# A change to a kernel

A Trainium2 kernel in raw Bass. Each change is traced through the code before it is run; then its result is given, and at the end why.

## The inputs

From the reference program:

~~~python
kernel_name = 'mk_macaron_d1_jaxref_r8_7b21a2'
_drawn_inputs = setup_inputs
def setup_inputs(seed: int=0):
    np.random.seed(seed)
    _w = jnp.asarray
    def _L0_attn_setup():
        import jax, jax.numpy as jnp
        import numpy as np
        HIDDEN = 256
        N_HEADS = 16
        N_KV_HEADS = 4
        HEAD_DIM = 128
        THETA = 10000.0
        MASK_NEG = -2.3819763e+38
        def apply_rotary_emb(x, theta=THETA):
            B, S, H, D = x.shape
            half = D // 2
            freqs = 1.0 / theta ** (jnp.arange(0, D, 2, dtype=jnp.float32) / D)
            ang = jnp.arange(S, dtype=jnp.float32)[:, None] * freqs[None, :]
            cos = jnp.cos(ang)[None, :, None, :]
            sin = jnp.sin(ang)[None, :, None, :]
            xf = x.astype(jnp.float32)
            x1, x2 = (xf[..., :half], xf[..., half:])
            real = x1 * cos - x2 * sin
            imag = x1 * sin + x2 * cos
            return jnp.concatenate([real, imag], axis=-1).astype(x.dtype)
        key = jax.random.key(seed)
        k1, k2, k3 = jax.random.split(key, 3)
        B, S = (2, 256)
        lim_qkv = 1.0 / np.sqrt(HIDDEN)
        lim_o = 1.0 / np.sqrt(N_HEADS * HEAD_DIM)
        x = jax.random.normal(k1, (B, S, HIDDEN), dtype=jnp.float32)
        Wqkv = jax.random.uniform(k2, (HIDDEN, (N_HEADS + 2 * N_KV_HEADS) * HEAD_DIM), minval=-lim_qkv, maxval=lim_qkv, dtype=jnp.float32)
        Wo = jax.random.uniform(k3, (N_HEADS * HEAD_DIM, HIDDEN), minval=-lim_o, maxval=lim_o, dtype=jnp.float32)
        return {'x': x, 'Wqkv': Wqkv, 'Wo': Wo}
    _L0_attn_in = _L0_attn_setup()
    def _L0_ffn_setup():
        import jax, jax.numpy as jnp
        import numpy as np
        B, T, D, F, E, K = (2, 128, 256, 96, 16, 2)
        key = jax.random.key(seed)
        k0, k1, k2, k3, k4 = jax.random.split(key, 5)
        scale = 0.02
        return {'x': jax.random.normal(k0, (B, T, D), dtype=jnp.float32), 'router_w': jax.random.normal(k1, (D, E), dtype=jnp.float32) * scale, 'gate_w': jax.random.normal(k2, (E, D, F), dtype=jnp.float32) * scale, 'up_w': jax.random.normal(k3, (E, D, F), dtype=jnp.float32) * scale, 'down_w': jax.random.normal(k4, (E, F, D), dtype=jnp.float32) * scale}
    _L0_ffn_in = _L0_ffn_setup()
    _d = {'L0_attn_x': _L0_attn_in['x'], 'L0_attn_Wqkv': _L0_attn_in['Wqkv'], 'L0_attn_Wo': _L0_attn_in['Wo'], 'L0_ffn_router_w': _L0_ffn_in['router_w'], 'L0_ffn_gate_w': _L0_ffn_in['gate_w'], 'L0_ffn_up_w': _L0_ffn_in['up_w'], 'L0_ffn_down_w': _L0_ffn_in['down_w']}
    _x0 = _d['L0_attn_x']
    _d['L0_attn_x'] = jax.random.normal(jax.random.fold_in(jax.random.key(seed), 1), (4, 512, 256), dtype=_x0.dtype)
    del _x0
    return _d
def setup_inputs(seed=0):
    import zlib
    import numpy as np
    out = dict(_drawn_inputs(seed))
    spreads = {}
    factors = {'L0_ffn_router_w': 8.0,
     'L0_ffn_gate_w': 7.789,
     'L0_ffn_up_w': 7.719,
     'L0_ffn_down_w': 7.69}
    for name, (base, spread) in spreads.items():
        noise = np.random.default_rng([zlib.crc32(name.encode()), seed]).standard_normal(out[name].shape)
        drawn = base * np.exp(spread * noise) if base else spread * noise
        out[name] = jnp.asarray(drawn.astype(out[name].dtype))
    for name, factor in factors.items():
        out[name] = (out[name] * factor).astype(out[name].dtype)
    return out
~~~

## The kernel

This version passes the check below. Parts that the changes do not touch are left out, as marked.

~~~python
from contextlib import ExitStack
import concourse.bass as bass
import numpy as np
from concourse import mybir
F32 = mybir.dt.float32
F32R = mybir.dt.float32r
BF16 = mybir.dt.bfloat16
I32 = mybir.dt.int32
U32 = mybir.dt.uint32
ALU = mybir.AluOpType
ACT = mybir.ActivationFunctionType
AX_X = mybir.AxisListType.X
P = 128
EPS = 1e-5
TOP = 3.4028234e38
class Pool:
    def __init__(self, z, p, n, b0, b1, tiles, halves):
        self.p, self.n, self.b0, self.b1, self.tiles, self.halves = p, n, b0, b1, tiles, halves
        self.nt = (b1 - b0) * z.T
        self.t0 = b0 * z.T
        self.nh = self.nt // 2
        self.pairs = 2 * self.nt * P
        self.tokens = n * z.N + self.t0
        self.nr = 2 * self.nt
        self.ns = self.nr + z.E - 1
        self.end = tiles + self.ns
class Sizes:
    def __init__(self, x, wqkv, wo, router, gate):
        self.B, self.S, self.D = x
        self.E, _, self.F = gate
        self.T = self.S // P
        self.K = self.D // P
# ... lines 33 to 35 left out
        self.N = self.B * self.T
# ... lines 37 to 40 left out
def build(nc, A, z):
    with ExitStack() as ctx:
        program(nc, A, z, ctx)
def program(nc, A, z, ctx):
    B, S, D, E, F, T, K, G, KV, N = z.B, z.S, z.D, z.E, z.F, z.T, z.K, z.G, z.KV, z.N
    pools = []
    for n, b0, b1 in ((0, 0, 1), (0, 1, B), (1, 0, B - 1), (1, B - 1, B)):
        before = pools[-1] if pools else None
        pools.append(Pool(z, len(pools), n, b0, b1, before.end if before else 0,
                          before.halves + before.nh if before else 0))
    MT = max(q.nt for q in pools)
    NFIRST = pools[1].end
    def sb(name, shape, dt, at=ctx):
        return at.enter_context(nc.sbuf_tensor("sb_" + name, shape, dt))
    def sem(name):
        return ctx.enter_context(nc.semaphore(name))
    with ExitStack() as own:
        wF_raw = sb("wF_raw", [P, 40, 512], F32, own)
        wA_raw = sb("wA_raw", [P, 40, 512], F32, own)
    with ExitStack() as own:
        wF_mask = sb("wF_mask", [P, 40, 1024], BF16, own)
    def routing(at, name):
        nt = MT if name == "C" else N
        return {
            "L": sb("L" + name, [P, MT * E], F32, at),
# ... lines 66 to 69 left out
            "lm": sb("lm" + name, [P, 5 if name == "C" else 7, MT], F32, at),
        }
    def placing(at, name):
        return {
            "lg": sb("lg" + name, [P, 3, MT * E], F32, at),
            "mb": sb("mb" + name, [P, 2, MT * E], BF16, at),
            "cb": sb("cb" + name, [P, 2 * P + MT * E + T * E], BF16, at),
            "ex": sb("ex" + name, [P, 7, E], F32, at),
            "exi": sb("exi" + name, [P, 2, E], I32, at),
            "pf": sb("pf" + name, [P, 2, MT], F32, at),
# ... lines 80 to 91 stand in the diff
    x = sb("x", [P, B, T, D], F32)
    xf = sb("xf", [P, K, S], F32)
    work = sb("work", [P, T * D], F32)
    ident = sb("ident", [P, P], F32)
    wgt = sb("wgt", [P, N], F32)
    pos = sb("pos", [P, 2, N], I32)
    tab = sb("tab", [P, 4], I32)
    exponent = sb("exponent", [P, N], F32)
# ... lines 100 to 104 left out
    with ExitStack() as own:
        xT = sb("xT", [P, 2, K * P], F32, own)
        sg = sb("sg", [P, 2, F], F32, own)
        hT = sb("hT", [P, 2, P], F32, own)
        O = routing(own, "O")
        O.update(placing(own, "O"))
# ... lines 111 to 113 left out
    ropeB = sb("ropeB", [P, 2, S], F32)
    cos = sb("cos", [P, S], F32)
    sin = sb("sin", [P, S], F32)
    nmax = sb("nmax", [P, 2, G], F32)
# ... lines 118 to 127 stand in the diff
    x_in = [sem(f"x_in{b}") for b in range(B)]
    w_hi = sem("w_hi")
    w_lo = sem("w_lo")
    ident_in = sem("ident_in")
# ... lines 132 to 135 left out
    out_done = sem("out_done")
# ... lines 137 to 155 left out
    first_in = [sem(f"first_in{r}") for r in range(FR)]
    second_set = sem("second_set")
    scattered = [sem(f"scattered{p}") for p in range(4)]
    xg_in = [sem(f"xg_in{r}") for r in range(XR)]
# ... lines 160 to 162 left out
    silu_done = sem("silu_done")
    h_done = sem("h_done")
    ht_ps = sem("ht_ps")
    ht_done = sem("ht_done")
# ... lines 167 to 172 stand in the diff
    a0T_done = sem("a0T_done")
    ax_hi = sem("ax_hi")
    ax_lo = sem("ax_lo")
    axn_done = sem("axn_done")
# ... lines 177 to 209 left out
    KCOL, VCOL, VALUES = G, G + 1, G + 2
# ... lines 211 to 253 left out
    def group_order(engine, g, table=None, first=False):
        out, due = [], carried.get((engine, g - 1), [])
        for item in (table or ORDER)[engine].split():
# ... lines 257 to 259 left out
            due = [(wait - 1, w) for wait, w in due]
            if what == "recip":
                out += [("ln", k, step) for step in (LN_FIRST if first else LN_AT).get(k, ())]
            if g == LN_GROUP and what in ("J", "Ja", "Jd") and n == VALUES:
                due = [(after, (what, k, -1 - kk)) for kk, after in enumerate(AX_AFTER[what])]
            out += [w for wait, w in due if wait == 0]
            due = [(wait, w) for wait, w in due if wait > 0]
        carried[engine, g] = due
        return out
    AX_AFTER = {"J": (3, 7), "Ja": (2, 5), "Jd": (2, 6)}
# ... lines 270 to 272 left out
    order = [(k, n) for g in range(KV) for w, k, n in group_order("pe", g) if w == "J"]
# ... lines 274 to 284 left out
    def counts_of(b, k, col, counts):
        return counts or [JB[i] * b + v for i, v in enumerate(task_count(k, col))]
    def values_use(g):
        if g == 0:
            return G + 2
        n = next(n for n, (k, c) in enumerate(order) if c == VALUES and k // T == g - 1)
# ... lines 291 to 326 left out
    def qkv_w(g, col, k, part):
        at = (col % 2) * D + k * P
        return wA[:, 2 * (3 * g + col // 2) + part, at:at + P]
    def wo_w(g, h, part):
        hq = G * g + h
        at = (hq % 2) * D
        return wA[:, 2 * (z.UQ + hq // 2) + part, at:at + D]
    SCALE = -float(P) ** -0.5
    def mask_slots(n):
        at = (EVEN, ODD)[n] + 3
# ... lines 337 to 345 left out
    wF_flat = wF_raw[:].rearrange("p a c -> p (a c)")
    wA_flat = wA_raw[:].rearrange("p a c -> p (a c)")
    GU_AT, DN_AT = (0, 12 * 512), (12 * 512, EVEN * 512)
    def gu_w(n, at, width):
        return (wF_flat, wA_flat)[n][:, bass.ds(at + GU_AT[n], width)]
    def dn_w(n, at, width):
        return wF_flat[0:F, bass.ds(at + DN_AT[n], width)]
# ... lines 353 to 366 stand in the diff
        return xf[:].rearrange("p k s -> p (k s)")[:, t * D:(t + 1) * D]
    ROUTE = [O, O, C, O]
    def logit_row(q, t):
        if q.p == 2:
            return ROUTE[q.p]["L"][:, t * E:(t + 1) * E]
        return ps[:, logit_bank(q, t // 2), t * E:(t + 1) * E]
    def top_value(q, t):
        return ROUTE[q.p]["lg"][:, 0, 8 * t:8 * t + 8]
    def top_index(q, t):
        return ROUTE[q.p]["lg"][:, 0, 8 * MT + 8 * t:8 * MT + 8 * t + 8].bitcast(U32)
    def value_of(q, k):
        return ROUTE[q.p]["lg"][:, 0, 0:8 * q.nt].rearrange("p (t c) -> p t c", c=8)[:, :, k]
    def index_of(q, k):
        return ROUTE[q.p]["lg"][:, 0, 8 * MT:8 * MT + 8 * q.nt].bitcast(U32).rearrange("p (t c) -> p t c", c=8)[:, :, k]
    def plane(q, i):
        return ROUTE[q.p]["lg"][:, i - 1, 0:q.nt * E].rearrange("p (e t) -> p e t", e=E)
    def per_token(q, name, i):
        return ROUTE[q.p][name][:, i, 0:q.nt]
    def row_weights(q):
        return rows_of(q)[:, :, D:D + 1].rearrange("p j o -> p (j o)")
    def gap(q, i):
        return per_token(q, "lm", (5 if q.p == 0 else 3) + i)
    def onehot(q, i):
        return ROUTE[q.p]["mb"][:, i, 0:q.nt * E]
    def router_w(q, k):
        return ROUTE[q.p]["cf"][:, k * E:(k + 1) * E]
    def rising(q):
        return ROUTE[q.p]["cf"][:, K * E:(K + 1) * E]
    def slot_index(q):
        return ROUTE[q.p]["cf"][:, (K + 1) * E:(K + 1) * E + 1]
    def upper(q):
        return ROUTE[q.p]["cb"][:, 0:P]
    def ones(q):
        return ROUTE[q.p]["cb"][:, P:2 * P]
    def resets(q):
        at = 2 * P if q.nt == MT else 2 * P + MT * E
        return ROUTE[q.p]["cb"][:, at:at + q.nt * E]
# ... lines 404 to 406 left out
    ONE_YBANK = pools[1].tiles + 21
# ... lines 408 to 420 left out
        at = t * E if q.p == 2 else (2 * h + t) * E
        return ps[:, logit_bank(q, h), at:at + P].rearrange("p (o e) -> p o e", e=E)
    def ranks_at(q):
        return ps[:, rank_bank(q), MT * E:MT * E + q.nt * E]
    def counts_at(q):
        return ps[:, rank_bank(q), 2 * MT * E:2 * MT * E + E]
# ... lines 427 to 434 left out
    def y_bank(s):
        return YBANKS[s % 2] if s >= pools[2].tiles or s < ONE_YBANK else YBANKS[0]
    def y_at(s):
        return ps[:, y_bank(s), 0:D]
    def unit(u):
        return wA[:, 2 * u], wA[:, 2 * u + 1], wA_raw[:, 2 * u + 1]
    GU_PARTS, DN_PARTS = 4, 2
# ... lines 442 to 449 left out
    def spread(items, extra, start=0.0, end=1.0):
        items = list(items)
        L = len(items)
        at = [int(L * (start + (end - start) * j / max(len(extra), 1))) for j in range(len(extra))]
        for j, (a, e) in enumerate(zip(at, extra)):
# ... lines 455 to 459 left out
    def turn_of(engine, b):
        out = []
        for g in range(1, KV + 1):
            items = group_order(engine, g, first=b == 0)
# ... lines 464 to 472 left out
            if (b, g) in GATHERS and engine == "pool":
                items = spread(items, [("gather", 0, j) for j in GATHERS[b, g]], 0.0, 0.5 if g == 1 else 1.0)
            if (b, g) == (0, 1) and engine in ("act", "dve"):
                items = spread(items, [("weights", 0, u) for u in range(LATE, z.UA)], *SPLIT_LATE[engine])
            if b == B - 2 and g == KV:
                items = third_pool(engine, g - KV, items)
                if engine == "pool":
# ... lines 480 to 486 stand in the diff
        "act": {0: [(0, 0.4, range(0, 8))], 1: [(0.13, 0.28, range(12, 16))]},
        "dve": {0: [(0.73, 0.74, range(0, 2)), (0.87, 0.89, range(2, 4)), (0.92, 0.98, range(4, 6))], 1: [(0.48, 0.86, range(12, 19))], 2: [(0.17, 0.4, range(20, 22))]},
        "pool": {2: [(0.29, 1, range(0, 8))], 3: [(0, 1, range(8, 2 * 12))]},
    }
# ... lines 491 to 510 left out
    def third_pool(engine, g, items):
        due = [(int(len(items) * (start + (end - start) * j / len(steps))), n)
               for start, end, steps in SHARES[engine].get(g, []) for j, n in enumerate(steps)]
        out, after = [], AFTER[engine].get(g, {})
        for at, (what, k, n) in enumerate(items):
            out += [("third", 0, step) for place, step in due if place == at]
            out.append((what, k, n))
            step = after.get(f"{what},{k - (g or KV) * T},{n}")
            if step is not None:
                out.append(("third", 0, step))
        return out + [("third", 0, step) for place, step in due if place >= len(items)]
# ... lines 522 to 528 left out
    def steps(n):
        first, second = pools[2 * n:2 * n + 2]
        for i in range(-2, first.ns + second.ns + 2):
            q, at = (first, i) if i < first.ns else (second, i - first.ns)
            yield q, at, first.tiles + i
    def has_tile(n, at):
        return pools[2 * n].tiles <= at < pools[2 * n + 1].end
    def pool_of(at):
        return next(q for q in pools if at < q.end)
# ... lines 538 to 543 stand in the diff
        return 16 * (s // RING + 1)
    def last_in(r, end):
        return max(s for s in range(end) if s % RING == r)
    LOAD_FROM, SPLIT_FROM, LATE = 1, 9, z.UA - 2
# ... lines 548 to 553 left out
    def pair(n, j):
        if n == 1:
            return divmod(j, 2)
        b, r = divmod(j, 2 * T)
        k, t = divmod(r, T)
        return b * T + t, k
    def gathers_of(q):
# ... lines 561 to 567 stand in the diff
    NORMS += [C["rs"][:, :, 0:T], O["rs"][:, :, 0:T]]
    NORMS = list(enumerate(NORMS))
    chain = {"n": 0, "norms": 0}
    block = ctx.enter_context(nc.Block())
    def gate_up_weights(engine, n):
        width = E * z.GU // GU_PARTS
        for i in range(GU_PARTS):
            engine.dma_start((wF_flat, wA_flat)[n][:, GU_AT[n] + i * width:GU_AT[n] + (i + 1) * width],
                             A["wgu"][:, i * width:(i + 1) * width]).then_inc(w_in[n], 16)
    def down_weights(engine, n):
        width = E * D // DN_PARTS
        for i in range(DN_PARTS):
            engine.dma_start(wF_flat[0:F, DN_AT[n] + i * width:DN_AT[n] + (i + 1) * width],
                             A["wdn"][:, i * width:(i + 1) * width]).then_inc(w_in[n], 16)
    @block.sync
    def _(sp):
        def router_constants(q):
            sp.dma_start(ROUTE[q.p]["cf"][:], A["cf"]).then_inc(cf_in, 16)
        def rank_constants(q):
            sp.dma_start(ROUTE[q.p]["cb"][:], A["cb"]).then_inc(cb_in, 16)
        def load_tile(q, s):
            at = q.tiles + s
            if s == 0:
                sp.wait_ge(tab_done, q.p + 1)
            e = nc.values_load(tab[s:s + 1, q.p:q.p + 1], engines=[mybir.EngineType.SP], min_val=max(s - q.nr + 1, 0),
                               max_val=min(s, E - 1),
                               skip_runtime_bounds_check_because="an expert's first visit comes after its number of visits")
            if s == 0:
                sp.wait_ge(scattered[q.p], 16 * q.nt * (1 if q.n == 0 else 2))
            if at >= XR:
                sp.wait_ge(y_evac, at - XR + 1)
            sp.dma_start(tile_at(q, at), xs[q.p][bass.ds(e * -P + s * P, P), :]).then_inc(xg_in[at % XR], 16)
        def store_tile(q, s):
# ... lines 601 to 606 stand in the diff
            loads = [(first, s) for s in range(first.ns)] + [(second, s) for s in range(second.ns)]
            out = 0
# ... lines 609 to 620 stand in the diff
            sp.dma_start(x[:, b], A["x"][b]).then_inc(x_in[b], 16)
            if b == 0:
                sp.dma_start(ident[:], A["ident"]).then_inc(ident_in, 16)
                router_constants(pools[0])
                rank_constants(pools[0])
        gate_up_weights(sp, 0)
        down_weights(sp, 0)
        tiles(pools[0], pools[1], lambda: mask(0), pools[0].ns + 1)
        mask(1)
        for r in range(RING):
            sp.wait_ge(y_out[r], stored(last_in(r, NFIRST)))
        for u in range(LATE, z.UA):
            sp.dma_start(unit(u)[2], A["wattn"][u]).then_inc(raw_in[u], 16)
        sp.wait_ge(proj_done, projected(0))
        router_constants(pools[2])
        sp.wait_ge(proj_done, projected(1))
        rank_constants(pools[2])
        sp.wait_ge(proj_done, projected(KV - 1))
        gate_up_weights(sp, 1)
        sp.wait_ge(pv_done, (B - 1) * PB + tiles_before(LAST_GROUP))
        down_weights(sp, 1)
        sp.wait_ge(wo_done, (G // 2) * ((B - 1) * UB + 2 * T))
        def last_constants():
            sp.wait_ge(pt_done, B * PB)
# ... lines 645 to 653 stand in the diff
        sp.wait_ge(out_done, 16 * (B - 1 + T))
    @block.scalar
    def _(act):
        def load_unit(u):
            act.dma_start(unit(u)[2], A["wattn"][u]).then_inc(raw_in[u], 16)
# ... lines 659 to 662 left out
        def normalise(q, j):
            mv_q, rs_q = ROUTE[q.p]["mv"][:, 4], ROUTE[q.p]["rs"][:, 1]
            t = q.t0 + j
# ... lines 666 to 684 left out
        def gap_tanh(q):
            act.wait_ge(gap_done, q.p + 1)
            nc.scalar.activation(gap(q, 1), gap(q, 0), ACT.Tanh, scale=-0.5).then_inc(gtanh_done, 1)
# ... lines 688 to 693 left out
        def h_copy(s):
            act.wait_ge(ht_ps, s + 1)
            if s >= 2:
                act.wait_ge(y_ps, s - 1)
# ... lines 698 to 709 left out
        def experts(n):
            for q, i, at in steps(n):
# ... lines 712 to 721 left out
                elif at == 0:
                    act.dma_start(cos[:], A["cos"]).then_inc(tab_in, 16)
                elif at == 2:
                    act.dma_start(sin[:], A["sin"]).then_inc(tab_in, 16)
# ... lines 726 to 760 left out
        def rope_hi(b, k, col, counts=None):
# ... lines 762 to 767 left out
            first, dst, part = (first_k(g), k_at(g, 0), slice(0, S)) if col == KCOL else \
# ... lines 769 to 771 left out
        def exp(b, k, h):
# ... lines 773 to 775 left out
            own = prob[k % 2][:, h, 0:(i + 1) * P]
# ... lines 777 to 839 left out
    def _(dve):
        def link(ins):
            ins.then_inc(stat_step, 1)
            chain["n"] += 1
            dve.wait_ge(stat_step, chain["n"])
        def step(ins):
            ins.then_inc(stat_step, 1)
            chain["n"] += 1
# ... lines 848 to 860 left out
        def rsqrt_start(m, q):
            v, y = q[:, 0], q[:, 1]
            settle()
            nc.vector.scalar_tensor_tensor(q[:, 0], m[:, 3], 1.0 / D, m[:, 4], ALU.mult, ALU.add).then_inc(var_done, 1)
# ... lines 865 to 878 left out
        def rsqrt_end(m, q):
            nc.vector.scalar_tensor_tensor(m[:, 4], m[:, 0], -1.0, q[:, 1], ALU.mult, ALU.mult).then_inc(ln_done, 1)
        def rows(q, first, last):
# ... lines 882 to 884 left out
            for j in range(first, last):
                t = q.t0 + j
                at = t if q.p == 1 else j
                nc.vector.tensor_scalar(row(q, j), x[:, t // T, t % T], r["mv"][:, 0, at:at + 1], r["rs"][:, 1, at:at + 1],
                                        ALU.subtract, ALU.mult).then_inc(xn_done[0 if q.p == 1 else q.p], 1)
        def lcopy(q, h):
            dve.wait_ge(logit_done, q.halves + h + 1)
            nc.vector.tensor_copy(ROUTE[q.p]["L"][:, 2 * h * E:2 * (h + 1) * E], logits_at(q, h)).then_inc(lcopy_done, 1)
        def find_top(q, first, last):
# ... lines 894 to 900 left out
            for t in range(first, last):
# ... lines 902 to 905 left out
                else:
                    step(ins)
        def pick(q, k):
            a = rising(q).rearrange("p (e o) -> p e o", o=1).broadcast_to([P, E, q.nt])
            b = index_of(q, k).rearrange("p (o t) -> p o t", o=1).broadcast_to([P, E, q.nt])
            step(nc.vector.tensor_tensor(plane(q, 2 + k), a, b, ALU.is_equal))
            step(nc.vector.tensor_scalar(per_token(q, "lm", k), index_of(q, k), float(P), None, ALU.mult))
        def route(q, part):
# ... lines 914 to 916 left out
            elif part == 3:
                settle()
                nc.vector.tensor_tensor(gap(q, 0), value_of(q, 1), value_of(q, 0), ALU.subtract).then_inc(gap_done, 1)
# ... lines 920 to 924 left out
            else:
# ... lines 926 to 929 left out
                link(nc.vector.tensor_tensor(onehot(q, 0).rearrange("p (e t) -> p e t", e=E), plane(q, 2), plane(q, 3),
                                             ALU.add))
                nc.vector.tensor_tensor_scan(onehot(q, 1), resets(q), onehot(q, 0), 0.0, ALU.mult, ALU.add)\
                  .then_inc(onehot_done, 1)
        def places(q, part):
            r = ROUTE[q.p]
            end, count, first = (r["ex"][:, i] for i in (1, 4, 5))
            place = r["L"][:, 0:q.nt * E]
            if part == 0:
                dve.wait_ge(rank_done, q.p + 1)
                link(nc.vector.tensor_copy(count, counts_at(q)))
                link(nc.vector.tensor_tensor_scan(end, count, count, 0.0, ALU.add, ALU.max))
                link(nc.vector.tensor_tensor(first, end, count, ALU.subtract))
            elif part == 1:
                nc.vector.scalar_tensor_tensor(
                    place.rearrange("p (e t) -> p e t", e=E),
                    first.rearrange("p (e o) -> p e o", o=1).broadcast_to([P, E, q.nt]), 1.0,
                    ranks_at(q).rearrange("p (e t) -> p e t", e=E), ALU.mult, ALU.add).then_inc(rank_read, 1)
                dve.wait_ge(rank_read, q.p + 1)
            elif part == 2:
                at = 0 if q.p == 2 else q.t0
                for k in range(2):
                    link(nc.vector.tensor_tensor(plane(q, 1), plane(q, 2 + k), place.rearrange("p (e t) -> p e t", e=E),
                                                 ALU.mult))
                    link(nc.vector.tensor_reduce(per_token(q, "pf", k), turned(plane(q, 1)), AX_X, ALU.add))
                    nc.vector.tensor_copy(r["to"][:, k, at:at + q.nt], per_token(q, "pf", k)).then_inc(to_done, 1)
                nc.vector.tensor_tensor(pos[:, :, q.t0:q.t0 + q.nt], r["pf"][:, :, 0:q.nt], r["lm"][:, 0:2, 0:q.nt], ALU.add)\
# ... lines 957 to 959 left out
        def visits(q):
            r = ROUTE[q.p]
            scratch, first = r["ex"][:, 3], r["ex"][:, 5]
            link(nc.vector.tensor_scalar(r["exi"][:, 0], first, float(q.pairs - 1), None, ALU.min))
            link(nc.vector.tensor_scalar(r["exi"][:, 1], r["exi"][:, 0], 7, None, ALU.logical_shift_right))
            link(nc.vector.scalar_tensor_tensor(scratch, r["exi"][:, 1], slot_index(q), rising(q), ALU.subtract, ALU.add))
            link(nc.vector.tensor_scalar(scratch, scratch, 0.0, None, ALU.is_le))
            link(nc.vector.tensor_reduce(r["cnt"][:, 0:1], scratch, AX_X, ALU.add))
            nc.vector.tensor_scalar(tab[:, q.p:q.p + 1], r["cnt"][:, 0:1], -1.0, None, ALU.add).then_inc(tab_done, 1)
# ... lines 969 to 978 stand in the diff
            nc.vector.tensor_tensor(rest, raw, hi.bitcast(F32), ALU.subtract).then_inc(w_lo, 1)
        def h(s):
# ... lines 981 to 992 stand in the diff
                dve.wait_ge(acc_in[t], accumulated(1))
                norm_stats(stats, 0, t, t)
            if i == 19:
                mean_start(stats, mv)
# ... lines 997 to 999 left out
            if i in (21, 22):
                for t in range(2 * (i - 21), 2 * (i - 20)):
                    ins = nc.vector.tensor_scalar(a0_row(t), x[:, 0, t], mv[:, 0, t:t + 1], rs[:, 1, t:t + 1],
                                                  ALU.subtract, ALU.mult)
                ins.then_inc(axn_done, 1)
            elif i == 25:
                for kk in range(K):
                    dve.wait_ge(ax_hi, kk + 1)
                    nc.vector.tensor_tensor(xl_at(kk), ps[:, A0BANKS[kk]], xh_at(kk).bitcast(F32), ALU.subtract)\
# ... lines 1009 to 1018 left out
        def last_pool(i):
# ... lines 1020 to 1032 left out
                route(q, 0)
            elif 12 <= i < 18:
                route(q, i - 11)
            elif i == 19:
                shares(q)
# ... lines 1038 to 1045 stand in the diff
                if has_tile(n, at):
                    h(at)
                if q.p == 2 and i == 0:
                    x_add(B - 1, UB - 1, 2)
# ... lines 1050 to 1057 left out
                if q.p == 1:
                    first_norm(i)
                    do(0, BESIDE["dve"].get(i - q.ns, []))
                elif q.p == 2:
                    last_pool(i)
                elif q.p == 3 and ADD_FROM <= i:
                    gather_add(i - ADD_FROM)
        def gather_add(j):
            t, k = pair(1, j)
            xs_t = x[:, t // T, t % T]
# ... lines 1068 to 1076 stand in the diff
            if n < 2:
                if n == 0:
                    dve.wait_ge(proj_done, projected(0))
                    dve.wait_ge(xadd_done, G * UB * (B - 1))
# ... lines 1081 to 1102 left out
        def early_norm(b, n):
# ... lines 1104 to 1114 left out
            else:
                own = slice(b * T, (b + 1) * T)
                nc.vector.scalar_tensor_tensor(early[:, 0, own], mv[:, 0], -1.0, rs[:, 1], ALU.mult, ALU.mult)
                nc.vector.tensor_copy(early[:, 1, own], rs[:, 1]).then_inc(ln_done, 1)
        def task(b, k, col, counts=None):
# ... lines 1120 to 1122 left out
            if col < 0:
                dve.wait_ge(proj_act, c[0] + 1)
                nc.vector.tensor_tensor(xl_at(-1 - col), ps[:, bank], xh_at(-1 - col).bitcast(F32), ALU.subtract)\
                  .then_inc(proj_dve, 1)
                return
            if col == VALUES:
                dve.wait_ge(proj_act, c[0] + 1)
                nc.vector.tensor_tensor(v_at(g, 1), ps[:, bank], v_at(g, 0).bitcast(F32), ALU.subtract).then_inc(proj_dve, 1)
# ... lines 1131 to 1135 left out
            nc.vector.scalar_tensor_tensor(xf[:, rope_slot(col)], ps[:, bank], 1.0 if col == KCOL else SCALE, cos[:],
                                           ALU.mult, ALU.mult).then_inc(proj_dve, 1)
        def rope_lo(r):
            dve.wait_ge(q_hi, r + 1)
            hi, lo = (k_at(0, q) if FIRST[r] == KCOL else q_at(0, FIRST[r], q) for q in (0, 1))
            part = slice(0 if FIRST[r] == KCOL else P, S)
            nc.vector.tensor_tensor(lo[:, part], xf[:, r % 2, part], hi[:, part].bitcast(F32), ALU.subtract)\
# ... lines 1143 to 1158 left out
        def pt_los(b, k, j):
# ... lines 1160 to 1162 left out
            nc.vector.tensor_tensor(pT_at(tb, 1), ps[:, TBANK + tb % 2], pT_at(tb, 0).bitcast(F32), ALU.subtract).then_inc(pt_lo, 1)
# ... lines 1164 to 1168 left out
        def a_los(b, k):
            dve.wait_ge(a_hi, b * UB + k + 1)
            nc.vector.tensor_tensor(a_at(k, 1), ps[:, OBANK], a_at(k, 0).bitcast(F32), ALU.subtract).then_inc(a_lo, 1)
        def x_add(b, k, h):
# ... lines 1173 to 1179 left out
            nc.vector.scalar_tensor_tensor(x[:, b, i], ps[:, wo_bank(b, k, h // 2), at:at + D], rinv[:, k % 4, h:h + 1],
                                           x[:, b, i], ALU.mult, ALU.add).then_inc(xadd_done, 1)
# ... lines 1182 to 1217 left out
        def sort_norm(q):
            m, s = (O[name][:, :, q.t0:q.t0 + q.nt] for name in ("mv", "rs"))
# ... lines 1220 to 1223 left out
            mean_start(O["stats"][:, q.t0:q.t0 + q.nt], m)
# ... lines 1225 to 1228 left out
        def second_norm():
            m, s = (O[name][:, :, T:N] for name in ("mv", "rs"))
# ... lines 1231 to 1237 left out
        for part in (4, 5, 6):
# ... lines 1239 to 1241 left out
        for part in range(3):
# ... lines 1243 to 1247 left out
        for part in (3, 4, 5, 6):
            route(pools[1], part)
        shares(pools[1])
        for part in range(3):
# ... lines 1252 to 1258 left out
        for j in range(pools[3].ns + 2 - ADD_FROM, 2 * N):
            gather_add(j)
    @block.gpsimd
    def _(pool):
# ... lines 1263 to 1265 left out
        def place_of(q, k, t):
            t += 0 if q.p == 2 else q.t0
            return bass.IndirectOffsetOnAxis(ap=ROUTE[q.p]["to"][:, k, t:t + 1], axis=0)
        def scatter(q, n, k):
            if n == 0 and k == 0:
                pool.wait_ge(weight_done, q.p + 1)
# ... lines 1272 to 1279 stand in the diff
            parts = (range(0, q.nt // 2), range(q.nt // 2, q.nt))
            pool.wait_ge(to_done, 2 * q.p + 1)
            pool.wait_ge(weight_done, q.p + 1)
            for part, rows in enumerate(parts):
                for t in rows:
# ... lines 1285 to 1288 left out
                    nc.gpsimd.indirect_dma_start(out=xs[q.p][:], out_offset=place_of(q, 0, t), in_=rows_of(q)[:, t],
                                                 in_offset=None).then_inc(first_in[2 * q.p + part], 16)
            for part, rows in enumerate(parts):
                pool.wait_ge(first_in[2 * q.p + part], 16 * len(rows))
                own = slice(rows.start, rows.stop)
                nc.gpsimd.tensor_copy(row_weights(q)[:, own], wgt[:, q.t0 + rows.start:q.t0 + rows.stop]).then_inc(second_set, 1)
                pool.wait_ge(second_set, 2 * q.p + part + 1)
                pool.wait_ge(to_done, 2 * q.p + 2)
# ... lines 1297 to 1302 stand in the diff
            if j == gathers_of(q)[0]:
                pool.wait_ge(pos_done, q.p + 1)
# ... lines 1305 to 1318 stand in the diff
                                         compute_op=ALU.add).then_inc(acc_in[t], 16)
        def rope(b, k, col, counts=None):
            if col < 0 or col == VCOL:
                return
# ... lines 1323 to 1325 left out
            nc.gpsimd.tensor_tensor(ropeB[:, slot], ropeB[:, slot], sin[:], ALU.mult).then_inc(rope_mul, 1)
            pool.wait_ge(rope_mul, c[1] + 1)
            pool.wait_ge(proj_dve, c[2] + 1)
            nc.gpsimd.tensor_tensor(xf[:, slot], xf[:, slot], ropeB[:, slot], ALU.add).then_inc(rope_sum, 1)
        def rope_lo(b, k, col, counts=None):
# ... lines 1331 to 1334 left out
            part = slice(0 if col == KCOL else P, S)
            nc.gpsimd.tensor_tensor(lo[:, part], xf[:, rope_slot(col), part], hi[:, part].bitcast(F32), ALU.subtract)\
              .then_inc(q_lo, 1)
        def do(b, items):
            for what, k, n in items:
# ... lines 1340 to 1343 left out
                elif what == "gather":
                    gather(0, n)
                elif what == "power":
                    power(*NORMS[n])
                elif what == "third":
                    scatter(pools[2], *divmod(n, 2))
# ... lines 1350 to 1355 left out
        for j in gathers_of(pools[0]):
            gather(0, j)
        power(*NORMS[2])
        pool.wait_ge(tab_in, 32)
        for r in range(G + 1):
            rope(0, -1, FIRST[r], counts=first_counts(r))
        do(0, spread(head_of("pool"), [("gather", 0, j) for j in range(2 * T, 3 * T)], 0.55, 1.0))
        for b in range(B - 1):
# ... lines 1364 to 1375 stand in the diff
            return nc.tensor.matmul(out, lhsT, rhs, start=start, stop=stop)
        third = {"logits": 0, "ranks": 0}
        def logit_transposes(q, h):
            at = q.halves + h
# ... lines 1380 to 1394 left out
        def logits(q, h):
# ... lines 1396 to 1399 left out
            for t in range(2):
                for k in range(K):
                    columns = router_w(q, k).rearrange("p (o e) -> p o e", o=1).broadcast_to([P, P // E, E])
# ... lines 1403 to 1419 left out
        def expert_of(q, s):
            return nc.values_load(tab[s:s + 1, q.p:q.p + 1], engines=[mybir.EngineType.PE], min_val=max(s - q.nr + 1, 0),
                                  max_val=min(s, E - 1),
                                  skip_runtime_bounds_check_because="an expert's first visit comes after its number of visits")
        def tile_transposes(q, s):
            pe.wait_ge(xg_in[s % XR], loaded(s))
            for k in range(K):
                ins = nc.tensor.transpose(x_at(s)[:, k * P:(k + 1) * P], tile_at(q, s)[:, k * P:(k + 1) * P], ident[:])
# ... lines 1428 to 1439 left out
        def down(q, s, e):
# ... lines 1441 to 1447 left out
            if s >= 2:
                pe.wait_ge(y_evac, s - 1 if y_bank(s) != y_bank(s - 1) else s)
            mm(y_at(s), hT[0:F, s % 2], dn_w(q.n, e * D, D), True, True).then_inc(y_ps, 1)
        def beside(q, i):
            if q.p == 1 and i - q.ns in BESIDE["pe"]:
                do(0, BESIDE["pe"][i - q.ns])
            elif q.p == 1 and i == 23:
                pe.wait_ge(axn_done, 2)
                pe.wait_ge(y_evac, ONE_YBANK)
# ... lines 1457 to 1580 left out
        def project(b, k, half):
            g = (k // T) % KV
            pe.wait_ge(a_lo, b * UB + k + 1)
            if b == 0 and k == 0 and half == 0:
                pe.wait_ge(y_evac, NFIRST)
# ... lines 1586 to 1643 left out
def layouts(L0_attn_x, L0_attn_Wqkv, L0_attn_Wo, L0_ffn_router_w, L0_ffn_gate_w, L0_ffn_up_w, L0_ffn_down_w):
# ... lines 1645 to 1649 left out
    B, S, D, T, K, H, KV, G, E, F, N = z.B, z.S, z.D, z.T, z.K, z.H, z.KV, z.G, z.E, z.F, z.N
# ... lines 1651 to 1661 left out
    rising = np.tile(np.arange(E, dtype=f), (P, 1))
# ... lines 1663 to 1688 left out
~~~

## The check

Each version is built for the chip and then run in the instruction-level simulator with its race detector on. The run must end, and the outputs must be finite and agree with the reference within bounds. A version can fail by a data race, a semaphore race, a deadlock, NaN or inf, wrong values, a read of memory that it has not written, or a refusal by the build. The simulator fills memory that was never written with NaN and refuses most reads of bytes that still belong to an earlier tile.

## Change 1, to the kernel above

~~~diff
--- before.py
+++ after.py
@@ -80,12 +80,12 @@
             "cnt": sb("cnt" + name, [P, 2], F32, at),
             "to": sb("to" + name, [P, 2, MT if name == "C" else N], I32, at),
         }
-    RW = D + 1
+    RW = D + 1, D + 2
     with ExitStack() as own:
         sb("wF_below", [P, 40, 512], F32, own)
         lxC = sb("lxC", [P, 1, 512], F32, own)
         C = routing(own, "C")
-        rowC = sb("rowC", [P, MT, RW], F32, own)
+        rowC = sb("rowC", [P, MT, RW[1]], F32, own)
         C.update(placing(own, "C"))
     wF = sb("wF", [P, 40, 512], F32R)
     wA = sb("wA", [P, 40, 512], F32R)
@@ -118,10 +118,10 @@
     ssum = sb("ssum", [P, 2, G], F32)
     rinv = sb("rinv", [P, 4, G], F32)
     ps = ctx.enter_context(nc.psum_tensor("ps", [P, 8, 512], F32))
-    xs = [nc.dram_tensor(f"xs{n}", (pools[n].pairs, RW), F32) for n in range(2)]
-    xs += [xs[1], xs[0]]
-    ys = [nc.dram_tensor(f"ys{q.p}", (q.ns * P, D), F32) for q in pools]
-    RING, XR, FR, GR = 8, 10, 4, 16
+    RING, XR, FR, GR, ZR = 8, 10, 4, 4, 12
+    xs = [nc.dram_tensor(f"xs{n}", (q.pairs, RW[q.n]), F32) for n, q in enumerate(pools)]
+    ys = [nc.dram_tensor(f"ys{q.p}", (q.ns * P, D), F32) for q in pools[0:2]]
+    results = nc.dram_tensor("results", ((2 * N + ZR) * P, D), F32)
     PART_ROWS = [q.nt // 2 for q in pools[0:2] for _ in range(2)]
     w_in = [sem(f"w_in{n}") for n in range(2)]
     raw_in = [sem(f"raw_in{u}") for u in range(z.UA)]
@@ -167,6 +167,7 @@
     y_ps = sem("y_ps")
     y_evac = sem("y_evac")
     y_out = [sem(f"y_out{r}") for r in range(RING)]
+    sent = [sem(f"sent{r}") for r in range(ZR)]
     acc_in = [sem(f"acc_in{t}") for t in range(N)]
     gat_in = [sem(f"gat_in{r}") for r in range(GR)]
     gadd_done = sem("gadd_done")
@@ -353,14 +354,14 @@
     def tile_at(q, s):
         r = s % XR
         if r >= 7:
-            return work[:, (r - 7) * RW:(r - 6) * RW]
+            return work[:, (r - 7) * RW[q.n]:(r - 6) * RW[q.n]]
         flat, base = ((wF_flat, 20 * 512), (wA_flat, 27 * 512))[q.n]
-        return flat[:, base + r * RW:base + (r + 1) * RW]
+        return flat[:, base + r * RW[q.n]:base + (r + 1) * RW[q.n]]
     def rows_of(q):
         if q.p == 2:
             return rowC[:]
-        flat, at = (wF_flat, 24 * 512 + q.t0 * RW) if q.n == 0 else (wA_flat, 24 * 512)
-        return flat[:, at:at + q.nt * RW].rearrange("p (j c) -> p j c", c=RW)
+        flat, at = (wF_flat, 24 * 512 + q.t0 * RW[0]) if q.n == 0 else (wA_flat, 24 * 512)
+        return flat[:, at:at + q.nt * RW[q.n]].rearrange("p (j c) -> p j c", c=RW[q.n])
     def row(q, j):
         return rows_of(q)[:, j, 0:D]
     def a0_row(t):
@@ -480,7 +481,7 @@
                     items = spread(items, [("power", 0, 2 * B)], 0.8, 0.85)
             out += items
         return out
-    RESULTS_LEFT = 20
+    ROWS_AFTER = 21
     EARLY_ROWS = 8
     SHARES = {
         "pe": {},
@@ -538,6 +539,32 @@
     def yo(s):
         at = 36 * 512 + (s % RING) * D
         return wA_flat[:, at:at + D]
+    def result_at(s):
+        r = (s - NFIRST) % ZR
+        flat, at = (wA_flat, 36 * 512 + r * D) if r < RING else (wF_flat, 8 * 512 + (r - RING) * D)
+        return flat[:, at:at + D]
+    def result_sent(s):
+        return 16 * ((s - NFIRST) // ZR + 1)
+    def last_sent(r, end):
+        return max(s for s in range(NFIRST, end) if (s - NFIRST) % ZR == r)
+    STEP = 128 * P
+    MS = max(q.ns for q in pools)
+    AT = 32 * 512
+    counting, dump, marks, near, target, share, seen = (
+        slice(AT + a, AT + b) for a, b in ((0, 3 * E), (480, 480 + ZR), (64, 64 + 2 * MS),
+                                           (160, 160 + 2 * ZR), (200, 200 + ZR), (220, 220 + N), (512, 512 + MS * E)))
+    def mark(q, s):
+        at = marks.start + (q.p - 2) * MS + s
+        return wF_flat[:, at:at + 1]
+    def near_at(s, i, width=1):
+        at = near.start + 2 * ((s - NFIRST) % ZR) + i
+        return wF_flat[:, at:at + width]
+    def dump_at(s):
+        at = dump.start + (s - NFIRST) % ZR
+        return wF_flat[:, at:at + 1]
+    def target_at(s):
+        at = target.start + (s - NFIRST) % ZR
+        return wF_flat[:, at:at + 1].bitcast(I32)
     def loaded(s):
         return 16 * (s // XR + 1)
     def stored(s):
@@ -561,7 +588,7 @@
         return range(2 * q.t0, 2 * (q.t0 + q.nt))
     def accumulated(k):
         return 16 * (k + 1)
-    ADD_FROM = 7
+    ADD_FROM = 18
     def gathered(j):
         return wF_flat[:, (j % GR) * D:(j % GR + 1) * D]
     NORMS = [O["rs"][:, :, pools[p].t0:pools[p].t0 + pools[p].nt] for p in (0, 1)] + [rs[:]] * (2 * B - 2)
@@ -601,6 +628,17 @@
             at = q.tiles + s
             sp.wait_ge(y_evac, at + 1)
             sp.dma_start(ys[q.p][s * P:(s + 1) * P, :], yo(at)).then_inc(y_out[at % RING], 16)
+        def load_results(q):
+            for r in range(ZR):
+                sp.wait_ge(sent[r], result_sent(last_sent(r, q.end)))
+            for j in gathers_of(q):
+                t, k = pair(1, j)
+                if j >= GR:
+                    sp.wait_ge(gadd_done, j - GR + 1)
+                sp.dma_start(gathered(j), results[(k * N + t) * P:(k * N + t + 1) * P, :]).then_inc(gat_in[j % GR], 16)
+        def store_batch(b):
+            sp.wait_ge(gadd_done, 2 * T * (b + 1))
+            sp.dma_start(A["out"][b], x[:, b]).then_inc(out_done, 16)
         def mask(n):
             sp.dma_start(mask_slots(n), A["mask"]).then_inc(mask_in[n], 16)
         def tiles(first, second, then, at):
@@ -609,12 +647,12 @@
             for m, (q, s) in enumerate(loads):
                 if m == at:
                     then()
-                due = first.ns - RING if m == first.ns else m - XR + 1
+                due = 0 if first.n == 1 else first.ns - RING if m == first.ns else m - XR + 1
                 while out < due:
                     store_tile(*loads[out])
                     out += 1
                 load_tile(q, s)
-            while out < len(loads):
+            while out < len(loads) and first.n == 0:
                 store_tile(*loads[out])
                 out += 1
         for b in range(B):
@@ -645,9 +683,11 @@
             router_constants(pools[3])
             rank_constants(pools[3])
         tiles(pools[2], pools[3], last_constants, XR)
-        for b in range(B - 1):
-            sp.wait_ge(gadd_done, 2 * T * (b + 1))
-            sp.dma_start(A["out"][b], x[:, b]).then_inc(out_done, 16)
+        load_results(pools[2])
+        for b in range(B - 2):
+            store_batch(b)
+        load_results(pools[3])
+        store_batch(B - 2)
         for t in range(T):
             sp.wait_ge(gadd_done, 2 * T * (B - 1) + 2 * (t + 1))
             sp.dma_start(A["out"][B - 1][:, t], x[:, B - 1, t]).then_inc(out_done, 16)
@@ -969,10 +1009,37 @@
         def shares(q):
             dve.wait_ge(gtanh_done, q.p + 1)
             tanh = gap(q, 1)
-            step(nc.vector.tensor_scalar(row_weights(q), tanh, 0.25, 0.25, ALU.mult, ALU.add))
+            if q.n == 1:
+                own = per_token(q, "pf", 0)
+                other = per_token(q, "pf", 1)
+                link(nc.vector.tensor_scalar(own, rising(q)[:, q.t0:q.t0 + q.nt], float(P), slot_index(q), ALU.mult, ALU.add))
+                link(nc.vector.tensor_scalar(other, own, float(N * P), None, ALU.add))
+                for k, token in enumerate((own, other)):
+                    step(nc.vector.scalar_tensor_tensor(
+                        rows_of(q)[:, :, D + k:D + k + 1].rearrange("p j o -> p (j o)"), per_token(q, "lm", k), float(STEP // P),
+                        token, ALU.mult, ALU.add))
+            else:
+                step(nc.vector.tensor_scalar(row_weights(q), tanh, 0.25, 0.25, ALU.mult, ALU.add))
             nc.vector.tensor_scalar(wgt[:, q.t0:q.t0 + q.nt], tanh, -0.25, 0.25, ALU.mult, ALU.add)\
               .then_inc(weight_done, 1)
             settle()
+        def tile_marks(q):
+            r = ROUTE[q.p]
+            count, value = wF_flat[:, counting], r["ex"][:, 3]
+            if q.p == 2:
+                for i in range(3):
+                    step(nc.vector.tensor_scalar(count[:, i * E:(i + 1) * E], rising(q), float(i * E), None, ALU.add))
+                for i in range(ZR):
+                    step(nc.vector.tensor_scalar(wF_flat[:, dump][:, i:i + 1], slot_index(q), float((2 * N + i) * P), None,
+                                                 ALU.add))
+            step(nc.vector.tensor_scalar(wF_flat[:, share][:, q.t0:q.t0 + q.nt], gap(q, 1), 0.25, 0.25, ALU.mult, ALU.add))
+            link(nc.vector.scalar_tensor_tensor(value, r["exi"][:, 1], 1.0, rising(q), ALU.mult, ALU.add))
+            passed = wF_flat[:, seen][:, 0:q.ns * E].rearrange("p (s e) -> p s e", e=E)
+            own = wF_flat[:, marks.start + (q.p - 2) * MS:marks.start + (q.p - 2) * MS + q.ns]
+            link(nc.vector.tensor_tensor(passed, count[:, 0:q.ns].rearrange("p (s o) -> p s o", o=1).broadcast_to([P, q.ns, E]),
+                                         value.rearrange("p (o e) -> p o e", o=1).broadcast_to([P, q.ns, E]), ALU.is_ge))
+            link(nc.vector.tensor_reduce(own, passed, AX_X, ALU.add))
+            link(nc.vector.tensor_scalar(own, own, float(STEP), -float(STEP), ALU.mult, ALU.add))
         def weights_low(u):
             hi, rest, raw = unit(u)
             dve.wait_ge(w_hi, u + 1)
@@ -981,12 +1048,19 @@
             dve.wait_ge(silu_done, s + 1)
             nc.vector.tensor_tensor(sg[:, s % 2], sg[:, s % 2], gu_ps(s)[:, F:2 * F], ALU.mult).then_inc(h_done, 1)
         def evacuate(q, s):
+            if q.n == 1:
+                if s - NFIRST >= ZR:
+                    dve.wait_ge(sent[(s - NFIRST) % ZR], result_sent(s - ZR))
+                link(nc.vector.tensor_scalar(near_at(s, 0, 2).bitcast(I32), tile_at(q, s)[:, D:D + 2], mark(q, s - q.tiles),
+                                             None, ALU.subtract))
+                near_0, near_1 = (near_at(s, i).bitcast(U32) for i in range(2))
+                nc.vector.scalar_tensor_tensor(target_at(s), near_0, dump_at(s), near_1, ALU.min, ALU.min)
+                dve.wait_ge(y_ps, s + 1)
+                nc.vector.tensor_copy(result_at(s), y_at(s)).then_inc(y_evac, 1)
+                return
             dve.wait_ge(y_ps, s + 1)
             if s >= RING:
                 dve.wait_ge(y_out[s % RING], stored(s - RING))
-            if q.n == 1:
-                nc.vector.tensor_copy(yo(s), y_at(s)).then_inc(y_evac, 1)
-                return
             nc.vector.tensor_scalar(yo(s), y_at(s), tile_at(q, s)[:, D:D + 1], None, ALU.mult).then_inc(y_evac, 1)
         def first_norm(i):
             for t in {16: (0, 1), 17: (2,), 18: (3,)}.get(i, ()):
@@ -1038,8 +1112,12 @@
                 places(q, 0)
             elif 20 <= i < 23:
                 places(q, i - 19)
+            elif i == 26:
+                tile_marks(q)
         def experts(n):
             for q, i, at in steps(n):
+                if q.p == 2 and i == -2:
+                    tile_marks(q)
                 if q.p == 2 and i == 0:
                     x_add(B - 1, UB - 1, 0)
                     x_add(B - 1, UB - 1, 1)
@@ -1068,9 +1146,8 @@
             dve.wait_ge(gat_in[j % GR], 16 * (j // GR + 1))
             if k == 1:
                 dve.wait_ge(gadd_done, j)
-            q = pools[2] if t < pools[3].t0 else pools[3]
-            share = wgt[:, t:t + 1] if k else row_weights(q)[:, t - q.t0:t - q.t0 + 1]
-            nc.vector.scalar_tensor_tensor(xs_t, gathered(j), share, xs_t, ALU.mult, ALU.add).then_inc(gadd_done, 1)
+            part = wgt[:, t:t + 1] if k else wF_flat[:, share][:, t:t + 1]
+            nc.vector.scalar_tensor_tensor(xs_t, gathered(j), part, xs_t, ALU.mult, ALU.add).then_inc(gadd_done, 1)
         def third(n):
             q, r = pools[2], C
             m, s = r["mv"][:, :, 0:T], r["rs"][:, :, 0:T]
@@ -1272,8 +1349,6 @@
                 pool.wait_ge(to_done, 2 * q.p + 2)
                 pool.wait_ge(xt_ps, NFIRST)
                 pool.wait_ge(xn_done[q.p], q.nt)
-            elif q.p == 3 and n > 0 and k == 0:
-                pool.wait_ge(y_evac, q.tiles - RESULTS_LEFT + 2 * n)
             nc.gpsimd.indirect_dma_start(out=xs[q.p][:], out_offset=place_of(q, k, n), in_=rows_of(q)[:, n],
                                          in_offset=None).then_inc(scattered[q.p], 16)
         def scatter_parts(q):
@@ -1297,6 +1372,10 @@
                 for t in rows:
                     nc.gpsimd.indirect_dma_start(out=xs[q.p][:], out_offset=place_of(q, 1, t), in_=rows_of(q)[:, t],
                                                  in_offset=None).then_inc(scattered[q.p], 16)
+        def send(s):
+            pool.wait_ge(y_evac, s + 1)
+            nc.gpsimd.indirect_dma_start(out=results[:], out_offset=bass.IndirectOffsetOnAxis(ap=target_at(s), axis=0),
+                                         in_=result_at(s), in_offset=None).then_inc(sent[(s - NFIRST) % ZR], 16)
         def gather(n, j):
             t, k = pair(n, j)
             q = next(q for q in pools if q.n == n and j in gathers_of(q))
@@ -1305,14 +1384,6 @@
                 for r in range(RING):
                     pool.wait_ge(y_out[r], stored(last_in(r, q.end)))
             where = bass.IndirectOffsetOnAxis(ap=pos[:, k, t:t + 1], axis=0)
-            if n == 1:
-                if q.p == 2:
-                    pool.wait_ge(y_evac, pools[3].tiles + min(j + 1, pools[3].ns - 1))
-                if j >= GR:
-                    pool.wait_ge(gadd_done, j - GR + 1)
-                nc.gpsimd.indirect_dma_start(out=gathered(j), out_offset=None, in_=ys[q.p][:],
-                                             in_offset=where).then_inc(gat_in[j % GR], 16)
-                return
             if k == 1:
                 pool.wait_ge(acc_in[t], accumulated(0))
             nc.gpsimd.indirect_dma_start(out=x[:, t // T, t % T], out_offset=None, in_=ys[q.p][:], in_offset=where,
@@ -1364,12 +1435,12 @@
             do(b, turn_of("pool", b))
         do(B - 1, tail_of("pool"))
         power(*NORMS[2 * B + 1])
-        for n in range(pools[3].nt):
-            for k in range(2):
-                scatter(pools[3], n, k)
-        for q in pools[2:4]:
-            for j in gathers_of(q):
-                gather(1, j)
+        for s in range(NFIRST, pools[3].end):
+            send(s)
+            if s == NFIRST + ROWS_AFTER:
+                for n in range(pools[3].nt):
+                    for k in range(2):
+                        scatter(pools[3], n, k)
     @block.tensor
     def _(pe):
         def mm(out, lhsT, rhs, start, stop):
~~~

### Trace

1. The diff, hunk by hunk.
 - `RW` becomes (257, 258) and `rowC` is 258 wide.
 - `xs` becomes one DRAM tensor per pool. `ys` stays for pools 0 and 1 only. `results` has (32+12)*128 = 5632 rows. `GR` goes 16→4, and `ZR` = 12 is new.
 - `sent[12]` is added. `tile_at` and `rows_of` take the new widths.
 - `result_at` covers 12 slots: 8 in wA at 36*512 and 4 in wF at 8*512. Small tables start at wF `AT` = 32*512.
 - SP loads results itself, no longer stores second-half tiles, and stores the batches in a new order.
 - DVE: `shares` writes two codes per row, `tile_marks` is new, and `evacuate` computes scatter targets.
 - GpSimd: `send` replaces the second-half gathers, and the pool 3 scatter moves behind send 83.

2. Sizes. T=4, N=16, E=16. nt = 4, 12, 12, 4; ns = 23, 39, 39, 23; tiles start at 0, 23, 62, 101 and end at 124. `NFIRST` = 62, `MT` = 12, `MS` = 39.

3. Do the new columns collide?
 - Second-half tiles in wA run 13824 to 13824+7*258 = 15630. Pool 3 rows run 12288 to 13320. Results start at 18432.
 - `work` holds 3*258 = 774 of 1024.
 - In the tables: counting 0–48, marks 64–142, near 160–184, target 200–212, share 220–236, dump 480–492, seen 512–1136. All are disjoint.
 - `rowC` grows 48 bytes per partition.
 - The values of `EVEN` and `ODD`, and which attention buffers sit in wF slots 8–10 and 32–34, are left out. That part stays undecided.

4. Marks and codes. `lm[k]` is index*128, so the code is expert_k*16384 + token + k*2048, with token = t*128 + partition (`slot_index` serves as the partition number in `visits`). `value` is first tile + e, and `mark` is (number of e with value ≤ s, minus 1)*16384, the expert of visit s. Everything stays below 2^24, so fp32 is exact.

5. The target. `near` is code minus mark, stored as I32 and read as U32. A matching code gives 0..4095. A smaller expert gives a negative number, read as a huge one. A larger expert gives at least 16384 minus nothing, above the largest dump row, 5631. The min therefore picks the match, else the dump row of that partition. The values are right. All operands are SBUF, with F32 pointer scalars that `tile_marks` has written. `near` is linked before it is read.

6. Is the tile loaded when `evacuate` reads `tile_at(q, s)[:, D:D + 2]` before `dve.wait_ge(y_ps, s + 1)`? DVE has already run `h(s)`, with `dve.wait_ge(silu_done, s + 1)`. That rests on PE's gate matmul, whose transposes waited on `xg_in`. The slot is reloaded only after `y_evac`, incremented by the later copy. This read is ordered.

7. Ring and deadlock.
 - Evacuating s=74 waits for send 62, which follows `power(*NORMS[2 * B + 1])` on GpSimd. The last pool's routing starts before i=12, so the norm is due earlier than the twelve-slot ring fills; its exact step is left out.
 - After send 83 (pool 2, tile 21) GpSimd waits for pool 3's `to_done`, produced at i=21. DVE can run on to tile 33 before needing send 22 of the pool. No cycle.
 - SP's last tile load waits for `y_evac` 114, pool 3 tile 12. The first `gather_add` is at i=18, and seven steps (18..24) match the remainder starting at 7.
 - `gadd_done`, for GR=4: j=4 waits for 1, j=31 for 28. Batches store after 8, 16 and 24 adds. No hang there.

8. Semaphores. `sent[r]` rises for s+12 only after DVE has waited for the full count of s, so no partial counts mix. `gat_in[j % 4]` is separated the same way by `gadd_done`.

9. Removed waits. The `RESULTS_LEFT` wait only paced the scatter. The gather's waits on `y_evac` and `gadd_done` are replaced by the waits in `load_results`: all twelve `sent` counts up to `q.end`, then `gadd_done`. For pool 2, pool 3's sends write tokens 12*128 and above, or dump rows, apart from the rows being read.

10. Does every row of a tile have its own target, across sends? Both pairs of a token scatter the same row: `rows_of(q)[:, n]` goes to `place_of(q, 0, n)` and `place_of(q, 1, n)`, carrying both codes. `evacuate` compares codes only with the visit's expert, not with which pair the row stands for.
 - Take a token with experts a and a+1. Pool 2 has 3072 pairs over 16 experts, about 192 each, so a spans two or three tiles, and its last tile j2 also holds the first rows of a+1.
 - Suppose the token's a-row is in tile j1 and its (a+1)-row in j2. The visit (a, j1) targets results row `token`. In visit (a, j2) the (a+1)-row also matches code a and targets the same row.
 - So the row is written by two sends, usually consecutive ones, s and s+1.

11. Is send s+1 ordered behind send s? `send` waits only `pool.wait_ge(y_evac, s + 1)`. The `sent` wait lies in DVE, twelve tiles later. The Trainium skill's DMA page states that DMAs through the same engine or queue are not ordered in their writes and that only the completion semaphore orders them. So the two writes of that DRAM row are unordered. When both rows fall in one tile, one DMA names the row twice, against that page's demand for unique scatter indices.

12. Do the values suffer? Both writers hold the same expert's output for the same token, so whichever lands last is equally right. SP's read waits for all sends. No value fault follows. Adjacent top-two experts among 1536 tokens make the double write practically certain to occur, though whether indirect targets are tracked row by row is not shown.

13. Weighing. Indexing, ring depth, counts and waits hold. The fault found is two unordered writes of one `results` row by neighbouring sends, present on every schedule. The new wF table addresses are a lesser open point, also a race if wrong. The forecast is a data race on `results`, with a fair chance of passing if same-queue indirect writes are not compared.

Verdict before the run: it fails with a data race (chance of passing: 42 in 100).

### Result

The version failed with a data race.

~~~text
RaceCondition: Single-core race (core 0)
WRITE(results) without proper synchronization with prior op WRITE(results) that updates sent0 to 16, but this WRITE only waited on sent0 >= 0. Both are SDMA packets (numbered per (queue, engine) ring, over the whole run, in the order their producers registered them): prior is packet #88 on SWDGE queue 0 (qPoolDynamic) engine 0; current is packet #89 on SWDGE queue 0 (qPoolDynamic) engine 8: different SDMA engines of one queue, and nothing but a waited semaphore orders packets across engines. Remedy: wait the earlier DMA's semaphore before issuing the later one, or keep every packet of one dest [cut]
Prior Instruction I-10293 :  PL DMACopy out=[dt.float32@results_set:[[256, 5632], [1, 256]]] in=[dt.float32@sb_wA_raw_set+18432:[[20480, 128], [1, 256]], dt.int32@sb_wF_raw_set+16584:[[20480, 128], [1, 1]], R[Pool_last_index_10291]] queue=qPoolDynamic mode=Copy oob_is_err=True cce_op=AluOpType.bypass single_packet=False ant_dge_precooked=False  update:S[sent0]+=16
Current Instruction I-10297 :  PL DMACopy out=[dt.float32@results_set:[[256, 5632], [1, 256]]] in=[dt.float32@sb_wA_raw_set+18688:[[20480, 128], [1, 256]], dt.int32@sb_wF_raw_set+16585:[[20480, 128], [1, 1]], R[Pool_last_index_10295]] queue=qPoolDynamic mode=Copy oob_is_err=True cce_op=AluOpType.bypass single_packet=False ant_dge_precooked=False  update:S[sent1]+=16
~~~

## Trying a fix

Steps 10 and 11 found this fault: the prior send, updating sent0, and the current one, on engine 8, match the same pair in results. A repair must restrict each visit to lanes whose slot belongs to its expert; ordering sends would leave duplicates inside one DMA.

~~~diff
--- before.py
+++ after.py
@@ -551,7 +551,8 @@
     MS = max(q.ns for q in pools)
     AT = 32 * 512
-    counting, dump, marks, near, target, share, seen = (
+    counting, dump, marks, near, target, share, lanes, seen = (
         slice(AT + a, AT + b) for a, b in ((0, 3 * E), (480, 480 + ZR), (64, 64 + 2 * MS),
-                                           (160, 160 + 2 * ZR), (200, 200 + ZR), (220, 220 + N), (512, 512 + MS * E)))
+                                           (160, 160 + 2 * ZR), (200, 200 + ZR), (220, 220 + N), (240, 240 + MS),
+                                           (512, 512 + MS * E)))
     def mark(q, s):
         at = marks.start + (q.p - 2) * MS + s
@@ -1040,5 +1041,13 @@
                                          value.rearrange("p (o e) -> p o e", o=1).broadcast_to([P, q.ns, E]), ALU.is_ge))
             link(nc.vector.tensor_reduce(own, passed, AX_X, ALU.add))
-            link(nc.vector.tensor_scalar(own, own, float(STEP), -float(STEP), ALU.mult, ALU.add))
+            lane = wF_flat[:, lanes][:, 0:q.ns]
+            link(nc.vector.scalar_tensor_tensor(lane, own, -1.0, count[:, 0:q.ns], ALU.mult, ALU.add))
+            link(nc.vector.tensor_scalar(lane, lane, float(P), slot_index(q), ALU.mult, ALU.add))
+            link(nc.vector.tensor_scalar(value, r["ex"][:, 5], -float(P), None, ALU.add))
+            link(nc.vector.tensor_tensor(passed, lane.rearrange("p (s o) -> p s o", o=1).broadcast_to([P, q.ns, E]),
+                                         value.rearrange("p (o e) -> p o e", o=1).broadcast_to([P, q.ns, E]), ALU.is_ge))
+            link(nc.vector.tensor_reduce(lane, passed, AX_X, ALU.add))
+            link(nc.vector.tensor_scalar(own, own, -float((E - 1) * STEP), -float(STEP), ALU.mult, ALU.add))
+            link(nc.vector.scalar_tensor_tensor(own, lane, float(E * STEP), own, ALU.mult, ALU.add))
         def weights_low(u):
             hi, rest, raw = unit(u)
~~~

A lane owned by the visit's expert keeps its old mark. Otherwise the mark moves by a nonzero multiple of 16*16384, so each difference is negative or at least 16384, and the dump row wins. Every pair is then written once. Values stay exact below 2^24. The new 39 columns at 240 lie between share and dump. The risks are left-out reuse of ex plane 5 or these wF slots, and faults hidden behind the first send. Chance of passing: 66 in 100.

The patched version passed the check.

The run confirms that limiting each visit to the lanes its expert owns removes the race, and that the new columns and `ex` plane 5 hold where left-out lines had kept them in doubt; the patched version was not run on a chip. The patch cures the fault: no wait is added between sends, so they may still overlap, and no part of the change is given up. Pools 2 and 3, the only ones whose tiles are sent, both take their marks from `tile_marks`, so no other place needs mending.

## Why change 1 failed

The deciding rule is in the message and on the DMA page of the Trainium skill: sharing a queue does not order two DMAs that write one place; a waited completion semaphore does. The page also asks that the destination indices within one scatter be unique.

Before the change neither could be broken. SP stored each visit's tile whole into its own `s * P` rows of `ys`, and the gathers then picked each token's row through `pos`, so rows computed for a foreign expert were stored but never chosen.

On a chip both writers carry the same expert's output for the same token, and the read waits for all sends, so by the code either order leaves a right value: checker only (not run).

The trace in hindsight. Steps 10 and 11 decided it, and both hold. Step 1's "new order" is loose: the batches are still stored from 0 to 3, and only the result loads now stand before and between them. The open doubt of step 12, whether indirect targets are tracked row by row, is settled: the patched version still issues consecutive unordered sends into `results`, and differs in which rows they name. Step 11's second case, one DMA naming a row twice, is removed by the same repair. Step 3 left the wF neighbours undecided and step 7 left the norm's exact place open, both on left-out lines; the patched version keeps those existing addresses and that send order, and passed.

To carry over. When results are scattered by computed indices, work out whether two scatters can name one destination row, including through rows in a shared tile that belong to another expert, and look for a completion wait that orders them. Within one scatter no wait can stand between two writes, so its indices must be unique wherever the rows written differ or are added.
